# A change to a kernel

A Trainium2 kernel in raw Bass. Each change is traced through the code before it is run; then its result is given, and at the end why.

## The inputs

From the reference program:

~~~python
kernel_name = 'mk_sandwich_d1_jaxref_r4_c14b80'
_drawn_inputs = setup_inputs
def setup_inputs(seed: int=0):
    np.random.seed(seed)
    _w = jnp.asarray
    def _L0_attn_setup():
        import jax, jax.numpy as jnp
        import numpy as np
        D_MODEL = 256
        N_HEADS = 16
        HEAD_DIM = D_MODEL // N_HEADS
        MAX_LEN = 512
        BATCH = 2
        SEQ = 512
        key = jax.random.key(seed)
        ks = jax.random.split(key, 10)
        s = 1.0 / np.sqrt(D_MODEL)
        inp = {'x': jax.random.normal(ks[0], (BATCH, SEQ, D_MODEL), dtype=jnp.float32), 'Wq': jax.random.uniform(ks[1], (D_MODEL, D_MODEL), jnp.float32, -s, s), 'bq': jax.random.uniform(ks[2], (D_MODEL,), jnp.float32, -s, s), 'Wk': jax.random.uniform(ks[3], (D_MODEL, D_MODEL), jnp.float32, -s, s), 'bk': jax.random.uniform(ks[4], (D_MODEL,), jnp.float32, -s, s), 'Wv': jax.random.uniform(ks[5], (D_MODEL, D_MODEL), jnp.float32, -s, s), 'bv': jax.random.uniform(ks[6], (D_MODEL,), jnp.float32, -s, s), 'Wo': jax.random.uniform(ks[7], (D_MODEL, D_MODEL), jnp.float32, -s, s), 'bo': jax.random.uniform(ks[8], (D_MODEL,), jnp.float32, -s, s), 'rel_emb': jax.random.normal(ks[9], (MAX_LEN * 2 - 1, HEAD_DIM), dtype=jnp.float32)}
        return inp
    _L0_attn_in = _L0_attn_setup()
    def _L0_ffn_setup():
        import jax, jax.numpy as jnp
        import numpy as np
        B, S, D = (8, 1024, 256)
        E, R, K = (6, 16, 2)
        key = jax.random.key(seed)
        ks = jax.random.split(key, 9)
        sc = 0.02
        return {'x': jax.random.normal(ks[0], (B, S, D), jnp.float32), 'base_W': jax.random.normal(ks[1], (D, D), jnp.float32) * sc, 'base_b': jax.random.normal(ks[2], (D,), jnp.float32) * sc, 'shared_A': jax.random.normal(ks[3], (R, D), jnp.float32) * sc, 'shared_B': jax.random.normal(ks[4], (D, R), jnp.float32) * sc, 'routed_A': jax.random.normal(ks[5], (E, R, D), jnp.float32) * sc, 'routed_B': jax.random.normal(ks[6], (E, D, R), jnp.float32) * sc, 'router_W': jax.random.normal(ks[7], (E, D), jnp.float32) * sc, 'router_b': jax.random.normal(ks[8], (E,), jnp.float32) * sc}
    _L0_ffn_in = _L0_ffn_setup()
    _d = {'L0_attn_x': _L0_attn_in['x'], 'L0_attn_Wq': _L0_attn_in['Wq'], 'L0_attn_bq': _L0_attn_in['bq'], 'L0_attn_Wk': _L0_attn_in['Wk'], 'L0_attn_bk': _L0_attn_in['bk'], 'L0_attn_Wv': _L0_attn_in['Wv'], 'L0_attn_bv': _L0_attn_in['bv'], 'L0_attn_Wo': _L0_attn_in['Wo'], 'L0_attn_bo': _L0_attn_in['bo'], 'L0_attn_rel_emb': _L0_attn_in['rel_emb'], 'L0_ffn_base_W': _L0_ffn_in['base_W'], 'L0_ffn_base_b': _L0_ffn_in['base_b'], 'L0_ffn_shared_A': _L0_ffn_in['shared_A'], 'L0_ffn_shared_B': _L0_ffn_in['shared_B'], 'L0_ffn_routed_A': _L0_ffn_in['routed_A'], 'L0_ffn_routed_B': _L0_ffn_in['routed_B'], 'L0_ffn_router_W': _L0_ffn_in['router_W'], 'L0_ffn_router_b': _L0_ffn_in['router_b']}
    _x0 = _d['L0_attn_x']
    _d['L0_attn_x'] = jax.random.normal(jax.random.fold_in(jax.random.key(seed), 1), (16, 1024, 256), dtype=_x0.dtype)
    del _x0
    return _d
def setup_inputs(seed=0):
    import zlib
    import numpy as np
    out = dict(_drawn_inputs(seed))
    spreads = {}
    factors = {}
    for name, (base, spread) in spreads.items():
        noise = np.random.default_rng([zlib.crc32(name.encode()), seed]).standard_normal(out[name].shape)
        drawn = base * np.exp(spread * noise) if base else spread * noise
        out[name] = jnp.asarray(drawn.astype(out[name].dtype))
    for name, factor in factors.items():
        out[name] = (out[name] * factor).astype(out[name].dtype)
    return out
~~~

## The kernel

This version passes the check below. Parts that the changes do not touch are left out, as marked.

~~~python
from contextlib import ExitStack
import numpy as np
import concourse.bass as bass
from concourse import mybir
B, L, D = 16, 1024, 256
H, HD = 16, 16
MAX_LEN = 512
NREL = 2 * MAX_LEN - 1
E, R = 6, 16
P = 128
NT = B * L // P
TPB = L // P
JC = L // P
NJP = JC // 2
IW = 32
NI = P // IW
NG = NJP * NI
ROWS = 96
SPLIT = (0, 0, 1)
SPLIT_ST = (0, 1, 0)
TWC = 3 * P
OCT = 8
RP = 3
# ... lines 24 to 26 left out
NU = 2 * L
NA = R + E * R
NH = NA + E
EPS = 1e-5
# ... lines 31 to 34 left out
def sandwich_kernel(nc, x, wqT, bq, wkT, bk, wvT, bv, woT, bo, relT, baseT, base_b,
                    shAT, shBT, roAT, roBT, rtT, rtb, out):
    f32, f16 = mybir.dt.float32, mybir.dt.float16
    ALU = mybir.AluOpType
    ACT = mybir.ActivationFunctionType
# ... lines 40 to 46 stand in the diff
        def sb(name, shape, dt=f32):
            return ctx.enter_context(nc.sbuf_tensor(name, shape, dt))
        def sem(name):
            return ctx.enter_context(nc.semaphore(name))
        ident = sb("ident", [P, P])
        ident16 = sb("ident16", [P, P], f16)
# ... lines 53 to 55 left out
        mhalf = sb("mhalf", [P, 1])
        eps = sb("eps", [P, 1])
        one = sb("one", [P, 1])
        w_q = sb("w_q", [P, 2, D])
        w_k = sb("w_k", [P, 2, D])
        w_v = sb("w_v", [P, 2, D])
        w_o = sb("w_o", [P, 2, D])
        w_base = sb("w_base", [P, 2, D])
        w_a = sb("w_a", [P, 2, NH])
        w_b = sb("w_b", [NA, D])
        w_q2 = sb("w_q2", [P, 2, 2, D], f16)
        w_k2 = sb("w_k2", [P, 2, 2, D], f16)
        w_v2 = sb("w_v2", [P, 2, 2, D], f16)
        w_o2 = sb("w_o2", [P, 2, 2, D], f16)
        w_base2 = sb("w_base2", [P, 2, 2, D], f16)
        w_a2 = sb("w_a2", [P, 2, 2, NH], f16)
        w_b2 = sb("w_b2", [NA, 2, D], f16)
        b_qk = sb("b_qk", [P, 4])
        b_v = sb("b_v", [P, D])
        b_o = sb("b_o", [P, D])
        b_base = sb("b_base", [P, D])
        b_rt = sb("b_rt", [P, E])
        relf = sb("relf", [HD, NREL])
        tf = sb("tf", [HD, NU + OCT - 1])
        th = sb("th", [HD, NU + OCT - 1], f16)
        tl = sb("tl", [HD, NU + OCT - 1], f16)
        tw = sb("tw", [P, RP, NJP, TWC], f16)
        ks = sb("ks", [ROWS, H // 2, L], f16)
        vs = sb("vs", [P, JC, H, 32])
        raw = sb("raw", [P, RP, H, P], f16)
        qm = sb("qm", [ROWS, 2, H, P], f16)
        rm = sb("rm", [P, NI, IW // OCT, RN * H], f16)
        prob = sb("prob", [P, 2, 2, H, P])
# ... lines 89 to 98 left out
        osum = sb("osum", [P, H, 17])
        rden = sb("rden", [P, H])
# ... lines 101 to 106 stand in the diff
        xT2 = sb("xT2", [P, 2, 2, P], f16)
        st0 = sb("st0", [P, 6])
        mv0 = sb("mv0", [P, 2])
        ve0 = sb("ve0", [P, 1])
        rs0 = sb("rs0", [P, 1])
        qkf = sb("qkf", [P, 4, P])
        qkb = sb("qkb", [P, 4, P])
        qkh = sb("qkh", [P, 4, P], f16)
        qkl = sb("qkl", [P, 4, P], f16)
        vf = sb("vf", [P, D])
        vpad = sb("vpad", [P, H, 32])
# ... lines 118 to 121 left out
        x1 = sb("x1", [P, D])
# ... lines 123 to 125 left out
        x1T2 = sb("x1T2", [P, 2, 2, P], f16)
        st1 = sb("st1", [P, 6])
        mv1 = sb("mv1", [P, 2])
        ve1 = sb("ve1", [P, 1])
        rs1 = sb("rs1", [P, 1])
        st2 = sb("st2", [P, 6])
        mv2 = sb("mv2", [P, 2])
        ve2 = sb("ve2", [P, 1])
        rs2 = sb("rs2", [P, 1])
        st3 = sb("st3", [P, 6])
        mv3 = sb("mv3", [P, 2])
# ... lines 137 to 158 left out
        y2 = sb("y2", [P, D])
        y2n = sb("y2n", [P, D])
        res = sb("res", [P, D])
        sc = ctx.enter_context(nc.psum_tensor("sc", [P, 6, 512], f32))
        pw = ctx.enter_context(nc.psum_tensor("pw", [P, 512], f32))
# ... lines 164 to 167 left out
        s_const = sem("s_const")
        s_cpool = sem("s_cpool")
        s_cdve = sem("s_cdve")
        s_tsplit = sem("s_tsplit")
        s_tst = sem("s_tst")
        s_tws = sem("s_tws")
        s_tw = [sem(f"s_tw{j}") for j in range(NJP)]
        s_ks = [sem(f"s_ks{j}") for j in range(NJP)]
        s_vs = [sem(f"s_vs{j}") for j in range(NJP)]
        s_raw = sem("s_raw")
        s_qm = sem("s_qm")
# ... lines 179 to 200 left out
        s_mv1 = sem("s_mv1")
# ... lines 202 to 204 left out
        s_mv2 = sem("s_mv2")
# ... lines 206 to 219 left out
        s_mv3 = sem("s_mv3")
# ... lines 221 to 223 left out
        s_x = sem("s_x")
        s_mv0 = sem("s_mv0")
        s_rs0 = sem("s_rs0")
        s_xn = sem("s_xn")
        s_xTp = sem("s_xTp")
        s_xT = sem("s_xT")
        s_qkp = sem("s_qkp")
        s_qkf = sem("s_qkf")
        s_qks = sem("s_qks")
        s_qkst = sem("s_qkst")
        s_vp = sem("s_vp")
        s_vf = sem("s_vf")
        s_v = sem("s_v")
        s_vst = sem("s_vst")
        s_nmr = sem("s_nmr")
        s_oT2 = sem("s_oT2")
        s_xT2 = sem("s_xT2")
        s_x1T2 = sem("s_x1T2")
        s_hT2 = sem("s_hT2")
        s_y = sem("s_y")
        s_yn = sem("s_yn")
# ... lines 245 to 259 stand in the diff
                for k in range(UNROLL):
                    tile(t + k, t + (k + TPB), att=True, proj=True, a=True, b=True, ph=2 + k)
# ... lines 262 to 264 left out
        def _(sp):
            def const(dst, src):
                sp.dma_start(dst, src).then_inc(s_const, 16)
# ... lines 268 to 307 stand in the diff
                                 if isinstance(it, int) else src[:, :, bass.ds(it * P, P)]).then_inc(s_raw, 16)
            def load_queries(b, it):
                for s in range(2):
                    for k, part in enumerate(SPLIT):
                        r = (3 * s + k) * HD
                        src = qk_s[part, 0, b].rearrange("(h s d) t -> s d h t", s=2, d=HD)
                        dst = qm[r:r + HD, it % 2, :, :].rearrange("p (h s) t -> p s h t", s=2)
                        sp.dma_start(dst[:, s, :, :], src[s, :, :, it * P:it * P + P]).then_inc(s_qm, 16)
            def load_keys(b, jp):
                for s in range(2):
                    for k, part in enumerate(SPLIT_ST):
                        r = (3 * s + k) * HD
                        src = qk_s[part, 1, b].rearrange("(h s d) t -> s d h t", s=2, d=HD)
                        j = 2 * P * jp
                        sp.dma_start(ks[r:r + HD, :, j:j + 2 * P], src[s, :, :, j:j + 2 * P])\
                          .then_inc(s_ks[jp], 16)
# ... lines 324 to 328 left out
            def after(sem, value):
                sp.wait_ge(sem, value)
                sp.sem_inc(s_step, 1)
            def tile(b, it, att, proj, a, bb, new=False, last=False, end=False, wrap=False, first=False):
# ... lines 333 to 357 left out
                if att and not end:
                    nit = 0 if last else it + 1
                    after(s_scores, t * NG + NI)
                    load_window(nit, 0)
# ... lines 362 to 368 stand in the diff
                if last and not end:
                    after(s_pv, t * NJP + 1)
                    load_values(b + 1, 0)
                if att and not end:
                    after(s_scores, t * NG + 2 * NI)
                    load_window(nit, 1)
# ... lines 375 to 381 stand in the diff
                            sp.dma_start(dst[:, :, it * P:it * P + P] if isinstance(it, int)
                                         else dst[:, :, bass.ds(it * P, P)],
                                         src[:, 2 * sel:2 * sel + 2, :]).then_inc(s_qkst, 16)
# ... lines 385 to 387 left out
                if att and not end:
                    after(s_scores, t * NG + 3 * NI)
                    load_window(nit, 2)
# ... lines 391 to 397 stand in the diff
                    after(s_pv, t * NJP + 3)
                    load_values(b + 1, 2)
                if bb:
                    after(s_res, t - 1)
# ... lines 402 to 417 stand in the diff
                load_keys(0, jp)
                load_values(0, jp)
# ... lines 420 to 433 left out
            batch(B - 2, turn=True)
            batch(B - 1, wrap=True, end=True)
# ... lines 436 to 442 stand in the diff
        def _(pool):
# ... lines 444 to 468 stand in the diff
                                base=-h0, pattern=[[-1, half_h], [0, P]], channel_multiplier=1)
                pool.drain()
# ... lines 471 to 479 left out
            def mask(i):
                for s, ((q, n), c) in enumerate(zip(RUNS, RCOL)):
                    src = raw[:, s, :, i * IW:(i + 1) * IW].rearrange("p h (m e) -> p m h e", e=OCT)
                    last = g.tensor_tensor(rm[:, i, :, c * H:(c + n) * H].rearrange("p m (h e) -> p m h e", e=n),
                                           src[:, :, :, q:q + n],
                                           mask_r[:, c:c + n].rearrange("p (a b e) -> p a b e", a=1, b=1)
                                           .to_broadcast((P, IW // OCT, H, n)), ALU.mult)
                last.then_inc(s_mask, 1)
# ... lines 488 to 491 left out
            def split(two, whole, inc):
                g.tensor_tensor(two[0], whole, ones_like(whole), ALU.mult)
                pool.drain()
                g.tensor_tensor(two[1], whole, two[0], ALU.subtract).then_inc(inc, 1)
            def ones_like(x):
                return one[0:x.shape[0], :].to_broadcast(tuple(x.shape))
            def flat(x):
# ... lines 499 to 508 stand in the diff
                    pool.wait_ge(s_x1T, t - 1)
# ... lines 510 to 518 stand in the diff
                    pool.wait_ge(s_part, t * NJP)
                    g.tensor_tensor(wp[:, :, :, :].rearrange("p j h d -> p (j h) d"),
                                    parts[:, :, :, :].rearrange("p j h d -> p (j h) d"),
                                    wst[:, :, :].rearrange("p j (h a) -> p (j h) a", a=1)
                                    .to_broadcast((P, NJP * H, 17)), ALU.mult).then_inc(s_wp, 1)
                    pool.drain()
# ... lines 525 to 527 left out
                    g.tensor_tensor(o2, wf[:, 0:n2], wf[:, n2:2 * n2], ALU.add)
                    pool.drain()
# ... lines 530 to 536 stand in the diff
                    pool.wait_ge(s_qkst, n * 64)
                    split([flat(qkh[:, :, :]), flat(qkl[:, :, :])], flat(qkb[:, :, :]), s_qks)
                if a:
                    pool.wait_ge(s_oT, t)
# ... lines 541 to 547 stand in the diff
                    pool.wait_ge(s_hT, t - 1)
                    split([hT2[:, 0, :], hT2[:, 1, :]], hT[:, :], s_hT2)
                if a:
                    pool.wait_ge(s_y0, t)
                    g.tensor_tensor(y[:, :], y0[:, :], b_o[:, :], ALU.add).then_inc(s_y, 1)
                if b:
                    pool.wait_ge(s_y20, t - 1)
                    g.tensor_tensor(y2[:, :], y20[:, :], b_base[:, :], ALU.add).then_inc(s_y2, 1)
# ... lines 556 to 569 left out
                if a:
                    pool.wait_ge(s_mv2, t)
                    rstd(rs2, mv2, ve2).then_inc(s_rs2, 1)
                if att:
                    for i in range(1, NI - 1):
                        pool.wait_ge(s_scores, t * NG + NG - NI + i + 1)
                        mask(i)
                if b:
# ... lines 578 to 592 stand in the diff
                out3 = bank.rearrange("p (h i) -> p h i", i=IW)
                j = (2 * jp + c) * P
                for h in range(H // 2):
                    last = mm(bank[:, 2 * h * IW:(2 * h + 2) * IW], ks[:, h, j:j + P],
                              qm[:, qb, 2 * h:2 * h + 2, i * IW:(i + 1) * IW],
                              start=(h == 0), stop=False, skip_group_check=True)
                for m in range(IW // OCT):
                    u = P - 1 - (i * IW + OCT * m) + c * P
                    for s, ((q, n), r) in enumerate(zip(RUNS, RCOL)):
                        last = mm(out3[:, :, OCT * m + q:OCT * m + q + n], tw[:, s, jp, u:u + P],
# ... lines 603 to 631 left out
            def transpose2(dst, src):
                for c in range(2):
                    last = nc.tensor.transpose(dst[:, c * P:(c + 1) * P], src[:, c * P:(c + 1) * P],
                                               ident[:, :])
                return last
            def product(dst, *pairs):
                steps = [(lhs(i), rhs(j)) for lhs, rhs in pairs for i, j in ((0, 0), (0, 1), (1, 0))]
                for m, (lhs, rhs) in enumerate(steps):
                    last = mm(dst, lhs, rhs, start=(m == 0), stop=(m == len(steps) - 1))
                return last
            def both(lhs, rhs, cols=slice(None)):
                return [(lambda i, c=c: lhs[:, i, c, cols], lambda j, c=c: rhs[:, j, c, :]) for c in range(2)]
# ... lines 644 to 675 left out
            def wide(t, n, g, att, proj, a):
                jp, k = divmod(g, NI)
                if k and (a if jp == 0 else att):
                    pj = (jp - 1) % NJP
                    if k == 1:
# ... lines 681 to 687 stand in the diff
                    elif k == 2:
                        pv(pj, 1).then_inc(s_pv, 1)
                    else:
                        transpose_parts(t * NJP + jp - 1)
                if k == 0 and jp < 3 and proj:
# ... lines 693 to 711 stand in the diff
                for g in range(NG):
                    jp, k = divmod(g, NI)
                    old = a if g == 0 else att
                    if att:
                        if k == 0:
                            pe.wait_ge(s_tw[jp], t * 16 + 16)
                            pe.wait_ge(s_ks[jp], batch_of(t) * 96 + 96)
                        if g == 0:
                            pe.wait_ge(s_qm, t * 96 + 96)
                        if jp == 0:
                            pe.wait_ge(s_mask, t * NI + k + 1)
                        free = t * NG + g - NBUF + 1
                        if not (isinstance(free, int) and free <= 0):
                            pe.wait_ge(s_exp, free)
                        scores(g, 0, buffer(ph, g), ph % 2)
                    if read is not None:
                        pe.wait_ge(*read)
                    if old:
                        transpose_max(t * NG + g)
                    if att:
                        scores(g, 1, buffer(ph, g), ph % 2).then_inc(s_scores, 1)
                    wide_first = k == 1 or g in (0, 8)
                    if wide_first:
                        wide(t, n, g, att, proj, a)
                    if old:
                        pe.wait_ge(s_nmr, t * NG + g)
                    read = mixed(t, g, att, a, b)
                    if not wide_first:
# ... lines 740 to 753 stand in the diff
                if not (isinstance(free, int) and free <= 0):
                    act.wait_ge(s_pv, free)
# ... lines 756 to 761 left out
            def tile(t, n, att, proj, a, b, ph=None):
                for g in range(NG):
# ... lines 764 to 790 left out
                    if g == 5 and b:
                        act.wait_ge(s_lg, t - 1)
                        A(eg[:, :], lg[:, :], ACT.Exp, bias=nlm[:, 0:1], accum_out=gsum[:, :]).then_inc(s_eg, 1)
                    if k == 2 and old:
                        act.wait_ge(s_pv, stage + 1)
                        copy(ot[:, :, :].rearrange("p c i -> p (c i)"), pw[:, :]).then_inc(s_ot, 1)
                    if k == 3 and old:
                        act.wait_ge(s_ott, stage + 1)
                        if jp == 1 and a:
                            act.wait_ge(s_wp, t)
# ... lines 801 to 815 stand in the diff
                        copy(oT[:, :, :].rearrange("p c i -> p (c i)"), p_t).then_inc(s_oT, 1)
# ... lines 817 to 819 left out
        @block.vector
# ... lines 821 to 855 stand in the diff
                v.tensor_reduce(r1[:, 0:2 * H], sc[:, 2 * buf:2 * buf + 2, :].rearrange("p c (h i) -> p (c h) i", i=IW),
                                axis=AX.X, op=ALU.max, apply_transpose=True).then_inc(s_rmax, 1)
            def spread(g, count):
                jp, i = divmod(g, NI)
                dve.wait_ge(s_maxT, count)
                part = nm[0:H, jp % 2, i * IW:(i + 1) * IW]
# ... lines 862 to 864 left out
                v.tensor_tensor(nmm[0:H, :, :], part.rearrange("h (a i) -> h a i", a=1)
                                .to_broadcast((H, 2, IW)), mask_h[:, :, :], ALU.mult).then_inc(s_nm, 1)
            def side(g, t, n, proj, a, b):
                if g == 1 and a:
                    dve.wait_ge(s_nmt, t * NJP)
                    v.tensor_reduce(nmin[:, :], nmt[:, :, :].rearrange("p j h -> p h j"), axis=AX.X,
                                    op=ALU.min)
                    dve.drain()
# ... lines 873 to 883 stand in the diff
                    v.tensor_tensor(lg[:, :], hf[:, NA:NH], b_rt[:, :], ALU.add)
                    dve.drain()
                    v.tensor_reduce(nlm[:, :], lg[:, :], axis=AX.X, op=ALU.max, negate=True).then_inc(s_lg, 1)
                if g == 5 and b:
                    dve.wait_ge(s_eg, t - 1)
                    v.reciprocal(rg[:, :], gsum[:, :])
                    dve.drain()
# ... lines 891 to 913 left out
                if g == 9 and b:
                    dve.drain()
                    v.reciprocal(rss[:, :], ssume[:, :])
                    dve.drain()
                    v.tensor_scalar(swn[:, :], sw[:, :], rss[:, 0:1], None, ALU.mult)
                    dve.drain()
                    v.tensor_tensor(hw[:, R:NA].rearrange("p (e r) -> p e r", r=R),
                                    hf[:, R:NA].rearrange("p (e r) -> p e r", r=R),
                                    swn[:, :].rearrange("p (e a) -> p e a", a=1).to_broadcast((P, E, R)),
# ... lines 923 to 938 stand in the diff
                if g == 15 and a:
                    dve.wait_ge(s_rs2, t)
                    normal(xn1[:, :], x1[:, :], mv2, rs2).then_inc(s_xn1, 1)
            def tile(t, n, att, proj, a, b, ph=None):
                for g in range(NG):
                    if a if g == 0 else att:
                        spread((g - 1) % NG, t * NG + g)
                    if att:
                        maxima(buffer(ph, g), t * NG + g + 1)
                    side(g, t, n, proj, a, b)
# ... lines 949 to 977 left out
~~~

## The check

Each version is built for the chip and then run in the instruction-level simulator with its race detector on. The run must end, and the outputs must be finite and agree with the reference within bounds. A version can fail by a data race, a semaphore race, a deadlock, NaN or inf, wrong values, a read of memory that it has not written, or a refusal by the build. The simulator fills memory that was never written with NaN and refuses most reads of bytes that still belong to an earlier tile.

## Change 1, to the kernel above

~~~diff
--- before.py
+++ after.py
@@ -40,7 +40,7 @@
     AX = mybir.AxisListType
     qk_s = nc.dram_tensor("qk_s", (2, 2, B + 1, D, L), f16, kind="Internal").ap()
     v_s = nc.dram_tensor("v_s", ((B + 1) * TPB, P, H * 32), f32, kind="Internal").ap()
-    t_s = nc.dram_tensor("t_s", (2, HD, NU + OCT - 1), f16, kind="Internal").ap()
+    t_s = nc.dram_tensor("t_s", (3, HD, NU + OCT - 1), f16, kind="Internal").ap()
     tw_s = nc.dram_tensor("tw_s", (RP, P, NU), f16, kind="Internal").ap()
     ctx = ExitStack()
     with ctx:
@@ -101,6 +101,14 @@
         o = sb("o", [P, H, HD])
         oT = sb("oT", [P, 2, P])
         oT2 = sb("oT2", [P, 2, 2, P], f16)
+        x_all = prob[:, 0, 0, :, :].rearrange("p h i -> p (h i)")
+        xp = [x_all[:, k * D:(k + 1) * D] for k in range(TPB)]
+        stp = sb("stp", [P, TPB, 6])
+        mvp = sb("mvp", [P, TPB, 2])
+        vep = sb("vep", [P, TPB])
+        rsp = sb("rsp", [P, TPB])
+        qkh1 = sb("qkh1", [P, 4, P], f16)
+        qkl1 = sb("qkl1", [P, 4, P], f16)
         xin = sb("xin", [P, D])
         xn = sb("xn", [P, D])
         xT = sb("xT", [P, 2, P])
@@ -245,15 +253,32 @@
         s_y2 = sem("s_y2")
         s_y2n = sem("s_y2n")
         s_step = sem("s_step")
-        N_CONST = 20 * 16
+        s_const2 = sem("s_const2")
+        s_rel = sem("s_rel")
+        s_x0 = sem("s_x0")
+        s_cid = sem("s_cid")
+        s_mvp = sem("s_mvp")
+        s_rsp = sem("s_rsp")
+        s_wk = sem("s_wk")
+        s_whi = sem("s_whi")
+        s_xnp = sem("s_xnp")
+        s_tp = sem("s_tp")
+        s_xsp = sem("s_xsp")
+        s_qkpp = sem("s_qkpp")
+        s_qkbp = sem("s_qkbp")
+        s_qksp = sem("s_qksp")
+        s_vpp = sem("s_vpp")
+        s_vvp = sem("s_vvp")
+        N_CONST = 8 * 16
+        N_CONST2 = 12 * 16
+        first_T = [xT2, x1T2]
+        first_h = [qkh, qkh1]
+        first_l = [qkl, qkl1]
         block = ctx.enter_context(nc.Block())
         def batch_of(t):
             return t // TPB
         assert (NT - 2) % UNROLL == 0
         def passes(eng, tile):
-            tile(-TPB, 0, att=False, proj=True, a=False, b=False)
-            with eng.Fori(1, TPB) as n:
-                tile(n - TPB, n, att=False, proj=True, a=False, b=False)
             tile(0, TPB, att=True, proj=True, a=False, b=False, ph=0)
             tile(1, TPB + 1, att=True, proj=True, a=True, b=False, ph=1)
             with nc.Fori(2, NT, UNROLL, engines=(eng.engine,), hint_back_edge=True) as t:
@@ -268,40 +293,31 @@
             def two(a):
                 return a.rearrange("(c p) n -> p c n", p=P)
             sp.sem_inc(s_out, 16)
-            const(relf[:, :], relT)
-            for dst, src in ((w_q, wqT), (w_k, wkT), (w_v, wvT), (w_o, woT), (w_base, baseT)):
+            sp.dma_start(x_all[:, 0:2 * D].rearrange("p (c d) -> p c d", d=D),
+                         x[0:2 * P, :].rearrange("(c p) d -> p c d", p=P)).then_inc(s_x0, 16)
+            for dst, src in ((w_q, wqT), (w_k, wkT), (w_v, wvT)):
                 const(dst[:, :, :], two(src))
-            const(w_a[:, :, 0:R], two(shAT))
-            const(w_a[:, :, R:NA], two(roAT))
-            const(w_a[:, :, NA:NH], two(rtT))
-            const(w_b[0:R, :], shBT)
-            const(w_b[R:NA, :], roBT)
             for c in range(2):
                 const(b_qk[:, c:c + 1], bq[c * P:(c + 1) * P].rearrange("(p a) -> p a", a=1))
                 const(b_qk[:, 2 + c:3 + c], bk[c * P:(c + 1) * P].rearrange("(p a) -> p a", a=1))
-            for dst, src in ((b_v, bv), (b_o, bo), (b_base, base_b), (b_rt, rtb)):
-                const(dst[:, :], src.rearrange("(a n) -> a n", a=1).to_broadcast((P, src.shape[0])))
-            const(xin[:, :], x[0:P, :])
-            assert N_CONST == 16 * 20
-            sp.wait_ge(s_xn, 1)
-            sp.dma_start(xin[:, :], x[P:2 * P, :]).then_inc(s_x, 16)
+            const(b_v[:, :], bv.rearrange("(a n) -> a n", a=1).to_broadcast((P, D)))
+            assert N_CONST == 16 * 8
+            sp.wait_ge(s_tsplit, 1)
+            sp.dma_start(t_s[0], th[:, :]).then_inc(s_tst, 16)
+            sp.dma_start(t_s[2], th[:, :]).then_inc(s_tst, 16)
             sp.wait_ge(s_tsplit, 2)
-            sp.dma_start(t_s[0], th[:, :]).then_inc(s_tst, 16)
             sp.dma_start(t_s[1], tl[:, :]).then_inc(s_tst, 16)
-            sp.wait_ge(s_tst, 32)
-            for k in range(RP * OCT):
-                q, part = divmod(k, 3)
-                r = k % OCT * HD
-                sp.dma_start(tw_s[k // OCT, r:r + HD, :],
-                             t_s[SPLIT_ST[part], :, OCT - 1 - q:OCT - 1 - q + NU]).then_inc(s_tws, 16)
-            sp.wait_ge(s_tws, RP * OCT * 16)
+            sp.wait_ge(s_tst, 48)
+            for q in range(OCT):
+                sp.dma_start(tw_s.rearrange("s p u -> (s p) u")[3 * HD * q:3 * HD * (q + 1), :],
+                             t_s.rearrange("k d u -> (k d) u")[:, OCT - 1 - q:OCT - 1 - q + NU]).then_inc(s_tws, 16)
             def load_window(it, jp):
                 u = (TPB - 1) * P - it * P + 2 * P * jp
                 src = tw_s.rearrange("s p u -> p s u")
                 sp.dma_start(tw[:, :, jp, :], src[:, :, bass.ds(u, TWC)] if not isinstance(u, int)
                              else src[:, :, u:u + TWC]).then_inc(s_tw[jp], 16)
-            def load_raw(b, it):
-                for k in range(RP * OCT):
+            def load_raw(b, it, some=range(RP * OCT)):
+                for k in some:
                     r = k % OCT * HD
                     src = qk_s[SPLIT[k % 3], 0, b].rearrange("(h d) t -> d h t", d=HD)
                     sp.dma_start(raw[r:r + HD, k // OCT, :, :], src[:, :, it * P:it * P + P]
@@ -362,7 +378,7 @@
                     if last:
                         load_keys(b + 1, 0)
                 if proj:
-                    after(s_xn, n + 2)
+                    after(s_xn, t + 2)
                     row = it * P if wrap else (n + 2) * P
                     sp.dma_start(xin[:, :], x[row:row + P, :] if isinstance(row, int)
                                  else x[bass.ds(row, P), :]).then_inc(s_x, 16)
@@ -375,7 +391,7 @@
                     if last:
                         load_keys(b + 1, 1)
                 if proj:
-                    after(s_qks, n + 1)
+                    after(s_qks, t + 1)
                     for part, src in ((0, qkh), (1, qkl)):
                         for sel in range(2):
                             dst = qk_s[part, sel, b + 1].rearrange("(c p) t -> p c t", p=P)
@@ -391,7 +407,7 @@
                     if last:
                         load_keys(b + 1, 2)
                 if proj:
-                    after(s_v, n + 1)
+                    after(s_v, t + 1)
                     dst = v_s[n] if isinstance(n, int) else v_s[bass.ds(n, 1)].rearrange("a p f -> (a p) f")
                     sp.dma_start(dst, vpad[:, :, :].rearrange("p h d -> p (h d)")).then_inc(s_vst, 16)
                 if last and not end:
@@ -402,16 +418,29 @@
                     row = (t - 2) * P
                     sp.dma_start(out[row:row + P, :] if isinstance(row, int)
                                  else out[bass.ds(row, P), :], res[:, :]).then_inc(s_out, 16)
-            tile(-1, 0, False, True, False, False)
-            with sp.Fori(1, TPB) as it:
-                tile(-1, it, False, True, False, False)
-            for jp in range(NJP):
-                load_window(0, jp)
+            def first_stores(k):
+                if k:
+                    sp.wait_ge(s_qkst, k * 64)
+                sp.wait_ge(s_qksp, k + 1)
+                for part, src in ((0, first_h[k % 2]), (1, first_l[k % 2])):
+                    for sel in range(2):
+                        sp.dma_start(qk_s[part, sel, 0].rearrange("(c p) t -> p c t", p=P)[:, :, k * P:(k + 1) * P],
+                                     src[:, 2 * sel:2 * sel + 2, :]).then_inc(s_qkst, 16)
+                sp.wait_ge(s_vvp, k + 1)
+                sp.dma_start(v_s[k], vpad[:, :, :].rearrange("p h d -> p (h d)")).then_inc(s_vst, 16)
+            first_stores(0)
+            for k in range(1, TPB):
+                first_stores(k)
+                if k < 7:
+                    load_raw(0, 0, range(4 * k - 4, 4 * k))
+                if k == 1:
+                    sp.wait_ge(s_tws, OCT * 16)
+                if k < 5:
+                    load_window(0, k - 1)
+            sp.wait_ge(s_xn, 1)
+            sp.dma_start(xin[:, :], x[(TPB + 1) * P:(TPB + 2) * P, :]).then_inc(s_x, 16)
+            sp.wait_ge(s_qm, 96)
             sp.wait_ge(s_qkst, TPB * 64)
-            sp.wait_ge(s_cpool, 1)
-            load_queries(0, 0)
-            load_raw(0, 0)
-            load_keys(0, 0)
             sp.wait_ge(s_vst, TPB * 16)
             load_values(0, 0)
             for jp in range(1, NJP):
@@ -436,7 +465,7 @@
             tile(B, 0, False, False, True, True)
             tile(B, 1, False, False, False, True)
             sp.wait_ge(s_out, NT * 16 + 16)
-            sp.wait_ge(s_x, (NT + TPB + 1) * 16)
+            sp.wait_ge(s_x, (NT + 1) * 16)
             sp.wait_ge(s_qkst, (NT + TPB) * 64)
             sp.wait_ge(s_vst, (NT + TPB) * 16)
         @block.gpsimd
@@ -444,25 +473,36 @@
             g = nc.gpsimd
             g.memset(ident[:, :], 1.0)
             g.memset(ident16[:, :], 1.0)
+            g.memset(mhalf[:, :], -0.5)
+            g.memset(eps[:, :], EPS)
+            g.memset(one[:, :], 1.0)
+            g.memset(vpad[:, :, :], 1.0)
+            pool.drain()
+            def keep(v, op, base, pattern, mult):
+                g.affine_select(out=v, in_=v, compare_op=op, fill=0.0, base=base, pattern=pattern,
+                                channel_multiplier=mult)
+            keep(ident[:, :], ALU.is_equal, 0, [[-1, P]], 1)
+            keep(ident16[:, :], ALU.is_equal, 0, [[-1, P]], 1)
+            pool.drain().then_inc(s_cid, 1)
+            def first_rstd(a, b):
+                v8 = lambda t: t[:, :].rearrange("p (k a) -> p k a", a=1)[:, a:b, :]
+                g.tensor_tensor(v8(vep), mvp[:, a:b, 1:2],
+                                eps[:, :].rearrange("p (k a) -> p k a", a=1).to_broadcast((P, b - a, 1)), ALU.add)
+                pool.drain()
+                g.tensor_tensor(v8(rsp), v8(vep), mhalf[:, :].rearrange("p (k a) -> p k a", a=1)
+                                .to_broadcast((P, b - a, 1)), ALU.pow).then_inc(s_rsp, 1)
+            pool.wait_ge(s_mvp, 2)
+            first_rstd(0, 2)
             g.memset(pick[:, :, :], 0.0)
             g.memset(mask_h[:, :, :], 1.0)
             g.memset(qm[:, :, :, :], 0.0)
             g.memset(mask_r[:, :], 1.0)
             g.memset(gate[:, :], -1.0)
             g.memset(best[:, :], -2.0)
-            g.memset(mhalf[:, :], -0.5)
-            g.memset(eps[:, :], EPS)
-            g.memset(one[:, :], 1.0)
-            g.memset(vpad[:, :, :], 1.0)
             g.memset(nmm[:, :, :], 0.0)
             g.memset(nm[:, :, :], 0.0)
             g.memset(r1[:, :], 0.0)
             pool.drain()
-            def keep(v, op, base, pattern, mult):
-                g.affine_select(out=v, in_=v, compare_op=op, fill=0.0, base=base, pattern=pattern,
-                                channel_multiplier=mult)
-            keep(ident[:, :], ALU.is_equal, 0, [[-1, P]], 1)
-            keep(ident16[:, :], ALU.is_equal, 0, [[-1, P]], 1)
             half_h = H // 2
             for h0 in (0, half_h):
                 g.affine_select(out=pick[:, :, :], in_=pick[:, :, :], compare_op=ALU.not_equal, fill=1.0,
@@ -499,10 +539,6 @@
                 return x.rearrange("p c i -> p (c i)")
             def tile(t, n, att, proj, a, b, ph=None):
                 if att:
-                    if isinstance(t, int) and t == 0:
-                        pool.wait_ge(s_raw, RP * OCT * 16)
-                        for i in range(NI - 1):
-                            mask(i)
                     pool.wait_ge(s_scores, t * NG)
                     mask(NI - 1)
                 if b:
@@ -510,9 +546,9 @@
                     split([flat(x1T2[:, k, :, :]) for k in range(2)], flat(x1T[:, :, :]), s_x1T2)
                     g.tensor_copy(x1b[:, :], x1[:, :])
                 if proj:
-                    pool.wait_ge(s_xT, n + 1)
+                    pool.wait_ge(s_xT, t + 1)
                     split([flat(xT2[:, k, :, :]) for k in range(2)], flat(xT[:, :, :]), s_xT2)
-                    pool.wait_ge(s_mv0, n + 2)
+                    pool.wait_ge(s_mv0, t + 2)
                     rstd(rs0, mv0, ve0).then_inc(s_rs0, 1)
                 if a:
                     pool.wait_ge(s_wst, t)
@@ -530,7 +566,7 @@
                     g.tensor_tensor(osum[:, :, :].rearrange("p h d -> p (h d)"), o2[:, 0:n2 // 2],
                                     o2[:, n2 // 2:n2], ALU.add).then_inc(s_osum, 1)
                 if proj:
-                    pool.wait_ge(s_qkf, n + 1)
+                    pool.wait_ge(s_qkf, t + 1)
                     g.tensor_tensor(qkb[:, :, :], qkf[:, :, :],
                                     b_qk[:, :].rearrange("p (e a) -> p e a", a=1).to_broadcast((P, 4, P)), ALU.add)
                     pool.drain()
@@ -541,7 +577,7 @@
                     split([flat(oT2[:, k, :, :]) for k in range(2)], flat(oT[:, :, :]), s_oT2)
                 if proj:
                     pool.wait_ge(s_vst, n * 16)
-                    pool.wait_ge(s_vf, n + 1)
+                    pool.wait_ge(s_vf, t + 1)
                     g.tensor_tensor(vpad[:, :, 0:HD], vf[:, :].rearrange("p (h d) -> p h d", d=HD),
                                     b_v[:, :].rearrange("p (h d) -> p h d", d=HD), ALU.add).then_inc(s_v, 1)
                 if b:
@@ -578,15 +614,23 @@
                     pool.wait_ge(s_y2n, t - 1)
                     pool.wait_ge(s_out, (t - 1) * 16)
                     g.tensor_tensor(res[:, :], y2n[:, :], x1b[:, :], ALU.add).then_inc(s_res, 1)
+            pool.wait_ge(s_mvp, TPB)
+            first_rstd(2, TPB)
             pool.wait_ge(s_mv0, 1)
             rstd(rs0, mv0, ve0).then_inc(s_rs0, 1)
+            for k in range(TPB):
+                if k == TPB - 1:
+                    pool.wait_ge(s_raw, RP * OCT * 16)
+                    for i in range(NI - 1):
+                        mask(i)
+                pool.wait_ge(s_qkbp, k + 1)
+                if k > 1:
+                    pool.wait_ge(s_qkst, (k - 1) * 64)
+                split([flat(first_h[k % 2][:, :, :]), flat(first_l[k % 2][:, :, :])], flat(qkb[:, :, :]), s_qksp)
             passes(pool, tile)
         @block.tensor
         def _(pe):
             mm = nc.tensor.matmul
-            pe.wait_ge(s_const, N_CONST)
-            pe.wait_ge(s_cpool, 1)
-            pe.wait_ge(s_cdve, 1)
             def scores(g, c, buf, qb):
                 jp, i = divmod(g, NI)
                 bank = sc[:, 2 * buf + c, :]
@@ -681,7 +725,7 @@
                         pe.wait_ge(s_exp, t * NG + g - 1)
                         pe.wait_ge(s_vs[pj], batch_of(t - 1 if jp == 0 else t) * 16 + 16)
                         if proj and jp < 3:
-                            pe.wait_ge((s_xT, s_qkf, s_vf)[jp], n + 1)
+                            pe.wait_ge((s_xT, s_qkf, s_vf)[jp], t + 1)
                         else:
                             pe.wait_ge(s_part, t * NJP + jp - 1)
                         pv(pj, 0)
@@ -693,19 +737,19 @@
                     if a if jp == 0 else att:
                         pe.wait_ge(s_part, t * NJP + jp - 1)
                     elif jp == 0:
-                        pe.wait_ge(s_vf, n)
+                        pe.wait_ge(s_vf, t)
                     if jp == 0:
-                        pe.wait_ge(s_xn, n + 1)
+                        pe.wait_ge(s_xn, t + 1)
                         transpose2(pw[:, 0:2 * P], xn).then_inc(s_xTp, 1)
                     elif jp == 1:
-                        pe.wait_ge(s_xT2, n + 1)
+                        pe.wait_ge(s_xT2, t + 1)
                         for m, w in enumerate((w_q2, w_k2)):
                             for e in range(2):
                                 last = product(pw[:, (2 * m + e) * P:(2 * m + e + 1) * P],
                                                *both(w, xT2, slice(e * P, (e + 1) * P)))
                         last.then_inc(s_qkp, 1)
                     else:
-                        pe.wait_ge(s_qkf, n + 1)
+                        pe.wait_ge(s_qkf, t + 1)
                         product(pw[:, 0:D], *both(xT2, w_v2)).then_inc(s_vp, 1)
             def tile(t, n, att, proj, a, b, ph=None):
                 read = None
@@ -740,14 +784,100 @@
                         wide(t, n, g, att, proj, a)
                     if old:
                         shift(buffer(ph, g - 1), t * NG + g)
+            def first_transpose(k):
+                if k > 1:
+                    pe.wait_ge(s_xsp, k - 1)
+                pe.wait_ge(s_xnp, k + 1)
+                transpose2(sc[:, k % 2, 0:2 * P], xp[k]).then_inc(s_tp, 1)
+            def first_products(k):
+                x2 = first_T[k % 2]
+                pe.wait_ge(s_xsp, k + 1)
+                if k > 1:
+                    pe.wait_ge(s_qkbp, k - 1)
+                for m, w in enumerate((w_q2, w_k2)):
+                    for e in range(2):
+                        last = product(sc[:, 2 + k % 2, (2 * m + e) * P:(2 * m + e + 1) * P],
+                                       *both(w, x2, slice(e * P, (e + 1) * P)))
+                last.then_inc(s_qkpp, 1)
+                if k > 1:
+                    pe.wait_ge(s_vvp, k - 1)
+                product(sc[:, 4 + k % 2, 0:D], *both(x2, w_v2)).then_inc(s_vpp, 1)
+            pe.wait_ge(s_cid, 1)
+            first_transpose(0)
+            first_transpose(1)
+            pe.wait_ge(s_cdve, 1)
+            first_products(0)
+            first_products(1)
+            first_transpose(2)
+            first_transpose(3)
+            for k in range(2, TPB):
+                first_products(k)
+                if k + 2 < TPB:
+                    first_transpose(k + 2)
+            pe.wait_ge(s_cpool, 1)
+            pe.wait_ge(s_cdve, 2)
+            pe.wait_ge(s_qkbp, TPB)
+            pe.wait_ge(s_vvp, TPB)
             passes(pe, tile)
         @block.scalar
         def _(act):
             A = nc.scalar.activation
-            act.wait_ge(s_const, N_CONST)
-            act.wait_ge(s_cdve, 1)
             def copy(dst, src):
                 return A(dst, src, ACT.Copy)
+            def const2(dst, src):
+                act.dma_start(dst, src).then_inc(s_const2, 16)
+            def two(a):
+                return a.rearrange("(c p) n -> p c n", p=P)
+            act.dma_start(relf[:, :], relT).then_inc(s_rel, 16)
+            const2(x_all[:, 2 * D:TPB * D].rearrange("p (c d) -> p c d", d=D),
+                   x[2 * P:TPB * P, :].rearrange("(c p) d -> p c d", p=P))
+            const2(xin[:, :], x[TPB * P:(TPB + 1) * P, :])
+            const2(w_o[:, :, :], two(woT))
+            const2(w_base[:, :, :], two(baseT))
+            const2(w_a[:, :, 0:R], two(shAT))
+            const2(w_a[:, :, R:NA], two(roAT))
+            const2(w_a[:, :, NA:NH], two(rtT))
+            const2(w_b[0:R, :], shBT)
+            const2(w_b[R:NA, :], roBT)
+            for dst, src in ((b_o, bo), (b_base, base_b), (b_rt, rtb)):
+                const2(dst[:, :], src.rearrange("(a n) -> a n", a=1).to_broadcast((P, src.shape[0])))
+            assert N_CONST2 == 16 * 12
+            act.wait_ge(s_const, N_CONST)
+            copy(w_q2[:, 0, :, :], w_q[:, :, :]).then_inc(s_whi, 1)
+            copy(w_v2[:, 0, :, :], w_v[:, :, :]).then_inc(s_whi, 1)
+            act.wait_ge(s_wk, 1)
+            copy(w_k2[:, 0, :, :], w_k[:, :, :]).then_inc(s_whi, 1)
+            act.wait_ge(s_const2, N_CONST2)
+            for w, w2 in ((w_o, w_o2), (w_base, w_base2), (w_a, w_a2)):
+                copy(w2[:, 0, :, :], w[:, :, :]).then_inc(s_whi, 1)
+            copy(w_b2[:, 0, :], w_b[:, :]).then_inc(s_whi, 1)
+            def first_queries():
+                act.wait_ge(s_cpool, 1)
+                act.wait_ge(s_qkst, 64)
+                for s in range(2):
+                    for k in range(3):
+                        r = (3 * s + k) * HD
+                        src = qk_s[SPLIT[k], 0, 0].rearrange("(h s d) t -> s d h t", s=2, d=HD)
+                        dst = qm[r:r + HD, 0, :, :].rearrange("p (h s) t -> p s h t", s=2)
+                        act.dma_start(dst[:, s, :, :], src[s, :, :, 0:P]).then_inc(s_qm, 16)
+            def first_keys():
+                act.wait_ge(s_qkst, 128)
+                for s in range(2):
+                    for k in range(3):
+                        r = (3 * s + k) * HD
+                        src = qk_s[SPLIT_ST[k], 1, 0].rearrange("(h s d) t -> s d h t", s=2, d=HD)
+                        act.dma_start(ks[r:r + HD, :, 0:2 * P], src[s, :, :, 0:2 * P]).then_inc(s_ks[0], 16)
+            for k in range(TPB):
+                act.wait_ge(s_qkpp, k + 1)
+                if k:
+                    act.wait_ge(s_qksp, k)
+                for e in range(4):
+                    last = A(qkb[:, e, :], sc[:, 2 + k % 2, e * P:(e + 1) * P], ACT.Identity, bias=b_qk[:, e:e + 1])
+                last.then_inc(s_qkbp, 1)
+                if k == 2:
+                    first_queries()
+                if k == 4:
+                    first_keys()
             def exp(g, buf, count, free):
                 jp, i = divmod(g, NI)
                 act.wait_ge(s_shift, count)
@@ -801,15 +931,15 @@
                         copy(parts[:, pj, :, :],
                              pw[:, :].rearrange("p (h d) -> p h d", d=32)[:, :, 0:17]).then_inc(s_part, 1)
                     if g == 0 and proj:
-                        act.wait_ge(s_xTp, n + 1)
+                        act.wait_ge(s_xTp, t + 1)
                         copy(xT[:, :, :].rearrange("p c i -> p (c i)"), pw[:, 0:2 * P]).then_inc(s_xT, 1)
                     if g == 4 and proj:
-                        act.wait_ge(s_qkp, n + 1)
-                        act.wait_ge(s_qks, n)
+                        act.wait_ge(s_qkp, t + 1)
+                        act.wait_ge(s_qks, t)
                         copy(qkf[:, :, :].rearrange("p e i -> p (e i)"), pw[:, :]).then_inc(s_qkf, 1)
                     if g == 8 and proj:
-                        act.wait_ge(s_vp, n + 1)
-                        act.wait_ge(s_v, n)
+                        act.wait_ge(s_vp, t + 1)
+                        act.wait_ge(s_v, t)
                         copy(vf[:, :], pw[:, 0:D]).then_inc(s_vf, 1)
                     if g == 8 and a:
                         act.wait_ge(s_oTp, t)
@@ -821,35 +951,78 @@
         def _(dve):
             v = nc.vector
             def stats(st, mv, src):
-                v.bn_stats(st[:, :], src)
+                v.bn_stats(st, src)
                 dve.drain()
-                return v.bn_aggr(mv[:, :], st[:, :])
+                return v.bn_aggr(mv, st)
             def normal(dst, src, mv, rs):
                 return v.tensor_scalar(dst, src, mv[:, 0:1], rs[:, 0:1], ALU.subtract, ALU.mult)
-            dve.wait_ge(s_const, N_CONST)
-            stats(st0, mv0, xin[:, :]).then_inc(s_mv0, 1)
-            v.tensor_scalar(w_k[:, :, :], w_k[:, :, :], HD ** -0.5, None, ALU.mult)
-            v.tensor_scalar(b_qk[:, 2:4], b_qk[:, 2:4], HD ** -0.5, None, ALU.mult)
-            dve.drain()
-            weights = ((w_q, w_q2), (w_k, w_k2), (w_v, w_v2), (w_o, w_o2), (w_base, w_base2), (w_a, w_a2))
-            for w, w2 in weights:
-                v.tensor_copy(w2[:, 0, :, :], w[:, :, :])
-            v.tensor_copy(w_b2[:, 0, :], w_b[:, :])
-            dve.drain()
-            for w, w2 in weights:
-                v.tensor_tensor(w2[:, 1, :, :], w[:, :, :], w2[:, 0, :, :], ALU.subtract)
-            v.tensor_tensor(w_b2[:, 1, :], w_b[:, :], w_b2[:, 0, :], ALU.subtract).then_inc(s_cdve, 1)
-            dve.wait_ge(s_rs0, 1)
-            normal(xn[:, :], xin[:, :], mv0, rs0).then_inc(s_xn, 1)
+            def first_stats(k):
+                stats(stp[:, k, :], mvp[:, k, :], xp[k]).then_inc(s_mvp, 1)
+            def first_normal(k):
+                v.tensor_scalar(xp[k], xp[k], mvp[:, k, 0:1], rsp[:, k:k + 1], ALU.subtract, ALU.mult).then_inc(s_xnp, 1)
+            def first_split(k):
+                x2 = first_T[k % 2]
+                src = sc[:, k % 2, 0:2 * P].rearrange("p (c i) -> p c i", i=P)
+                if k > 1:
+                    dve.wait_ge(s_vpp, k - 1)
+                dve.wait_ge(s_tp, k + 1)
+                v.tensor_copy(x2[:, 0, :, :], src)
+                dve.drain()
+                v.tensor_tensor(x2[:, 1, :, :], src, x2[:, 0, :, :], ALU.subtract).then_inc(s_xsp, 1)
+            def first_values(k):
+                if k:
+                    dve.wait_ge(s_vst, k * 16)
+                dve.wait_ge(s_vpp, k + 1)
+                v.tensor_tensor(vpad[:, :, 0:HD], sc[:, 4 + k % 2, 0:D].rearrange("p (h d) -> p h d", d=HD),
+                                b_v[:, :].rearrange("p (h d) -> p h d", d=HD), ALU.add).then_inc(s_vvp, 1)
+            def low(w, w2, whi):
+                dve.wait_ge(s_whi, whi)
+                return v.tensor_tensor(w2[:, 1, :, :], w[:, :, :], w2[:, 0, :, :], ALU.subtract)
+            dve.wait_ge(s_x0, 16)
+            first_stats(0)
+            first_stats(1)
             v.memset(tf[:, 0:OCT - 1], 0.0)
+            dve.wait_ge(s_rel, 16)
             v.tensor_copy(tf[:, OCT - 1:OCT - 1 + MAX_LEN], relf[:, NREL - MAX_LEN:NREL])
             v.tensor_copy(tf[:, OCT - 1 + MAX_LEN:OCT - 1 + MAX_LEN + NREL], relf[:, :])
             v.tensor_copy(tf[:, OCT - 1 + MAX_LEN + NREL:NU + OCT - 1],
                           relf[:, NREL - 1:NREL].to_broadcast((HD, NU - MAX_LEN - NREL)))
             dve.drain()
             v.tensor_copy(th[:, :], tf[:, :]).then_inc(s_tsplit, 1)
+            dve.wait_ge(s_const, N_CONST)
+            v.tensor_scalar(w_k[:, :, :], w_k[:, :, :], HD ** -0.5, None, ALU.mult)
+            v.tensor_scalar(b_qk[:, 2:4], b_qk[:, 2:4], HD ** -0.5, None, ALU.mult).then_inc(s_wk, 1)
+            dve.wait_ge(s_rsp, 1)
+            first_normal(0)
+            first_normal(1)
             dve.drain()
             v.tensor_tensor(tl[:, :], tf[:, :], th[:, :], ALU.subtract).then_inc(s_tsplit, 1)
+            low(w_q, w_q2, 1)
+            low(w_v, w_v2, 2)
+            dve.drain()
+            low(w_k, w_k2, 3).then_inc(s_cdve, 1)
+            first_split(0)
+            first_split(1)
+            dve.wait_ge(s_const2, N_CONST2)
+            for k in range(2, TPB):
+                first_stats(k)
+            stats(st0[:, :], mv0[:, :], xin[:, :]).then_inc(s_mv0, 1)
+            dve.wait_ge(s_rsp, 2)
+            first_normal(2)
+            first_normal(3)
+            first_values(0)
+            for k in range(2, TPB):
+                first_split(k)
+                first_values(k - 1)
+                if k + 2 < TPB:
+                    first_normal(k + 2)
+                if k in (3, 4, 5):
+                    low(*((w_o, w_o2), (w_base, w_base2), (w_a, w_a2))[k - 3], k + 1)
+            dve.wait_ge(s_whi, 7)
+            v.tensor_tensor(w_b2[:, 1, :], w_b[:, :], w_b2[:, 0, :], ALU.subtract).then_inc(s_cdve, 1)
+            dve.wait_ge(s_rs0, 1)
+            normal(xn[:, :], xin[:, :], mv0, rs0).then_inc(s_xn, 1)
+            first_values(TPB - 1)
             dve.wait_ge(s_cpool, 1)
             def maxima(buf, count):
                 dve.wait_ge(s_scores, count)
@@ -873,11 +1046,11 @@
                     v.tensor_tensor(dm[:, :, :], nmin[:, :].rearrange("p (a h) -> p a h", a=1)
                                     .to_broadcast((P, NJP, H)), nmt[:, :, :], ALU.subtract).then_inc(s_dm, 1)
                 if g == 2 and proj:
-                    dve.wait_ge(s_x, (n + 1) * 16)
-                    stats(st0, mv0, xin[:, :]).then_inc(s_mv0, 1)
+                    dve.wait_ge(s_x, (t + 1) * 16)
+                    stats(st0[:, :], mv0[:, :], xin[:, :]).then_inc(s_mv0, 1)
                 if g == 3 and proj:
-                    dve.wait_ge(s_rs0, n + 2)
-                    dve.wait_ge(s_xTp, n + 1)
+                    dve.wait_ge(s_rs0, t + 2)
+                    dve.wait_ge(s_xTp, t + 1)
                     normal(xn[:, :], xin[:, :], mv0, rs0).then_inc(s_xn, 1)
                 if g == 4 and b:
                     dve.wait_ge(s_hf, t - 1)
@@ -923,16 +1096,16 @@
                                     ALU.mult).then_inc(s_hw, 1)
                 if g == 12 and a:
                     dve.wait_ge(s_y, t)
-                    stats(st1, mv1, y[:, :]).then_inc(s_mv1, 1)
+                    stats(st1[:, :], mv1[:, :], y[:, :]).then_inc(s_mv1, 1)
                 if g == 13 and b:
                     dve.wait_ge(s_y2, t - 1)
-                    stats(st3, mv3, y2[:, :]).then_inc(s_mv3, 1)
+                    stats(st3[:, :], mv3[:, :], y2[:, :]).then_inc(s_mv3, 1)
                 if g == 13 and a:
                     dve.wait_ge(s_rs1, t)
                     normal(yn[:, :], y[:, :], mv1, rs1).then_inc(s_yn, 1)
                 if g == 14 and a:
                     dve.wait_ge(s_x1, t)
-                    stats(st2, mv2, x1[:, :]).then_inc(s_mv2, 1)
+                    stats(st2[:, :], mv2[:, :], x1[:, :]).then_inc(s_mv2, 1)
                 if g == 14 and b:
                     dve.wait_ge(s_rs3, t - 1)
                     normal(y2n[:, :], y2[:, :], mv3, rs3).then_inc(s_y2n, 1)
~~~

### Trace

**1. Hunks in order.**
- `t_s` grows to 3 slabs.
- New SBUF: `stp, mvp, vep, rsp, qkh1, qkl1`. `x_all`/`xp` alias `prob[:,0,0]`.
- 16 semaphores are added. `N_CONST` becomes 8*16 and `N_CONST2` 12*16. The preamble tiles leave `passes`.
- SP: x and constants split over two queues, table stores merged, `load_raw` takes a range.
- SP tile waits go from n to t. `first_stores` replaces the preamble; the `s_x` total is NT+1.
- Pool: memsets reordered, `s_cid`, `first_rstd`, early masks and splits, waits on t.
- PE: `first_transpose` and `first_products` on `sc` banks 0-5.
- ACT: `const2`, high weight halves, first queries and keys, biased copies to `qkb`.
- DVE: `stats` takes APs; `first_stats`, `first_normal`, `first_split`, `first_values`, `low`.

**2. Constant counts.** SP issues 3 weights + 4 `b_qk` pieces + 1 `b_v` = 8. ACT issues x, `xin`, `w_o`, `w_base`, three for `w_a`, two for `w_b`, three biases = 12. Both match. `relf` has `s_rel`, and x blocks 0-1 have `s_x0` (one DMA, wait 16). Every wait asks for its full total, so the piecewise +1s of a DMA cannot satisfy it early.

**3. Does the merged table keep its layout?** Formerly piece k went to flat row 16k, with q=k//3 and part=k%3. Now q covers rows 48q..48q+47, and slab `part` lies at 48q+16*part, the same row. The slabs are th, tl, th, which is `SPLIT_ST=(0,1,0)`. 8*48=384=RP*P. `s_tst` reaches 48 and `s_tws` 128; both waits precede `load_window`. Same bytes as before.

**4. Alias of `prob`.** H*P = 2048 = TPB*D floats, an exact fit. The last reader is `first_transpose(7)` on PE. ACT's first exponent needs shifted scores, issued on PE after that transpose and after `s_qkbp` 8. DVE's in-place normal precedes `s_xnp`, which PE waits for. No overlap in time.

**5. Weights.** DVE scales `w_k`, then `b_qk`, with `s_wk` on the second; ACT copies `w_k` only after `s_wk` 1. `s_whi` order on ACT is q, v, k, o, base, a, b. `low` asks 1, 2, 3, and in the loop k+1 = 4, 5, 6 for o, base, a, then 7. `low(w_k)` increments `s_cdve` last in DVE's strict FIFO. PE asks 1 before q/k/v products and 2 before `passes`. `th` is read for `tl` after a drain.

**6. Statistics.** Pool drains `eps`/`mhalf` before `first_rstd(0, 2)`, which waits `s_mvp` 2. The next waits 8, after DVE passed `s_const2`. `mvp[:, a:b, 1:2]` and the `v8` views are both (P, b-a, 1). DVE waits `s_rsp` 1, then 2. All `stats` calls for st0 to st3 pass APs.

**7. PSUM banks.** Transpose k writes bank k%2 after `s_xsp` k-1, when split k-2 has finished reading. Products write 2+k%2 after `s_qkbp` k-1 and 4+k%2 after `s_vvp` k-1, which free blocks k-2. Split k overwrites `first_T[k%2]` after `s_vpp` k-1, meaning product k-2 is done. At k=2 these are 1, 1, 1; at k=7, 6, 6, 6. Banks accessed together differ. Each DVE op has a single PSUM input, and all PSUM writes come from PE. Before `scores`, PE holds `s_qkbp` 8, `s_vvp` 8 and `s_xsp` 8.

**8. Does the startup ring close on itself?** PE runs T0 T1 P0 P1 T2 T3 P2 T4 P3 T5 P4 T6 P5 T7 P6 P7. DVE runs S0 S1, stats, N2 N3, V0, S2 V1 N4, S3 V2 N5, up to S7 V6, then `xn`, V7. P2 needs S2 and V0, both earlier on DVE than anything needing P2. T4 needs N4; N4 follows V1, which needs P1 and store 0. Store 0 needs Pool split 0, then ACT `qkb` 0, then P0. T7 needs N7, placed at k=5. V6 needs P6, which needs only S6, V4 and `s_qkbp` 5. No cycle on PE/DVE.

**9. Pool's late mask wait.** Before split 7 Pool waits `s_raw` 384. SP issues the last four pieces at k=6 after `first_stores(6)`, needing `s_qksp` 7 (splits 0-6) and `s_vvp` 7 (V6). Neither needs split 7. V7 follows `s_rs0` 1, which Pool gives before its loop. ACT at k=2 needs `s_cpool` 1 and `s_qkst` 64; at k=4, 128. SP provides the `s_qkst` values from stores 0 and 1. SP's wait `s_xn` 1 comes after store 7. It runs through.

**10. Can `s_qkst` be met by the wrong DMAs?** Store k waits k*64 before issuing four more, so 64 and 128 mean blocks 0 and 0-1 fully landed. `load_raw` pieces run at k=1..6 over 0..23, reading columns 0:128 of block 0. `first_keys` reads 0:256 after 128. Later stores write columns disjoint in address though interleaved by row. Pool's reuse of `first_h[k%2]` waits (k-1)*64. One `vpad` store is in flight: V(k) waits k*16.

**11. Removed waits.** SP no longer waits `s_cpool` before writing `qm`; ACT does in `first_queries`, and SP's `s_qm` 96 carries it forward. DVE writes `vpad` after Pool's memset through `s_cid`, PE and `s_vpp`. Pool overwrites `qkb` only after its own last split and `s_qkf`. Pool writes `xT2` in tile 0 after `s_xT` 1, which follows the PE products. `b_o` and `b_base` reach Pool through `s_mvp` 8. Six ACT key loads give `s_ks[0]` 96, the value PE asks.

**12. Shifted counters.** Tile 0 has n=8. `xin` and `xn` first hold block 8; SP then loads block 9 with `s_x` 16. Tile 0 asks `s_x` 16, `s_mv0` 2, `s_rs0` 2, `s_xT` 1, `s_qkf` 1, `s_vf` 1. Supplies: one initial `s_mv0`, `s_rs0`, `s_xn`, the `s_x` 16 of block 9's load, and zero `s_xT`, `s_qkf`, `s_vf`. SP's `s_xn` t+2 = 2 then loads block n+2=10. `s_qkst` n*64=512 and `s_vst` 128 keep n because the startup stores increment them. At t=127, `s_x` ends at 16+128*16=(NT+1)*16. Consistent. Lines around `s_step` are left out; no wait on it is printed.

**13. Space.** Growth is 192+64+32+32+2048 = 2368 bytes per partition. A full total cannot be formed with declarations left out, and the printed large buffers leave ample room.

**14. Weighing.** No step produced a fault. The riskiest access is early reading of `qk_s` while later columns are stored; `sp.wait_ge(s_qkst, k * 64)` before each group closes it for the bytes actually read. The `prob` alias is closed by PE's order before `scores`. The forecast is a pass, with residual risk in the hidden lines and in how interleaved DRAM accesses are judged.

Verdict before the run: it passes the check (chance of passing: 86 in 100).

### Result

The version passed the check. It also gave the right result on a Trainium2 chip.

## Why change 1 passed

A near version failed with a data race:

~~~text
PsumBankConflict: PSUM bank conflict (core 0): PE WRITE(sc) and the earlier Activation READ(sc) both use PSUM bank 3, partitions 0-31, and nothing orders them: the earlier instruction is Activation instruction #64 and engine PE is only synchronized with Activation instructions through #60.
Prior Instruction I-14540 : ACT Activation out=[dt.float32@qkb_set+384:[[512, 128], [1, 128]]] in=[dt.float32@sc_set+1920:[[3072, 128], [1, 128]], dt.float32@b_qk_set+3:[[4, 128], [1, 1]], 1, 0] func=ActivationFunctionType.Identity  update:S[s_qkbp]++1
[cut]
~~~

From that version to this one:

~~~diff
--- before.py
+++ after.py
@@ -817,4 +817,5 @@
             pe.wait_ge(s_cpool, 1)
             pe.wait_ge(s_cdve, 2)
+            pe.wait_ge(s_qkbp, TPB)
             pe.wait_ge(s_vvp, TPB)
             passes(pe, tile)
~~~

The startup uses `sc` banks 2 and 3 for Q/K products, which ACT reads into `qkb`; `passes` then reuses the same banks for scores. The wait inside the loop, `pe.wait_ge(s_qkbp, k - 1)`, reaches only 6 at k=7, so it covers blocks 0 to 5.

The near version still had `pe.wait_ge(s_vvp, TPB)`. That gives an indirect order up to block 6: `first_values(7)` waits `s_vst` 112, the store of `vpad` 6 follows `s_qksp` 7, and Pool's split 6 follows `s_qkbp` 7. At four ACT reads a block this fits the message's "only synchronized with Activation instructions through #60". Instruction #64 reads from `sc_set+1920` = 3*512+384, which is bank 3, e=3. It is likely block 7's last copy. The PE write is not named; it is likely the first score matmul into bank 3, since `buffer` is left out.

The added `pe.wait_ge(s_qkbp, TPB)` waits for all eight blocks. The increment sits on the fourth copy, and ACT is strict FIFO. The rule is the Trainium skill's PSUM page: engines must be kept apart by bank and quadrant. The message reports the same conflict. The passing version ran clean in the simulator, and the chip run gave the right result.

The trace in hindsight. The forecast was right. Step 7 decided it: it lists `s_qkbp` 8, `s_vvp` 8 and `s_xsp` 8 before `scores`, and the first is exactly the line that the near version lacked. It gave the loop waits as 6 at k=7, but did not say that a wait of 6 on `s_qkbp` leaves ACT's reads of blocks 6 and 7 open, or that `s_vvp` 8 alone covers ACT only through block 6. Step 14 ranked the `qk_s` reads as riskiest, and of the early reads, the line it quoted directly gates only the raw loads; ACT's queries and keys rest on ACT's own waits for `s_qkst` 64 and 128, given in step 9. Its doubt about interleaved DRAM accesses is settled for the checker by the pass. Step 13's total and step 12's `s_step` rested on left-out lines.

To carry over. When a startup phase double-buffers PSUM banks that the main loop then reuses, check that the writing engine waits for the final read of every bank, since the in-loop wait stops two blocks short and another engine's semaphore may cover one block less than needed.
